# A change to a kernel

A Trainium2 kernel in Tile. Each change is traced through the code before it is run; then its result is given, and at the end why.

## The inputs

From the reference program:

~~~python
kernel_name = 'mk_seq_postln_d2_jaxref_r8_0ca6f2'
~~~

The reference program's inputs, by name, type and shape:

~~~text
L0_attn_x: float32 [8, 512, 128]
L0_attn_W_qkv: float32 [384, 128]
L0_attn_b_qkv: float32 [384]
L0_attn_W_out: float32 [128, 128]
L0_attn_b_out: float32 [128]
L0_ffn_w_gate: float32 [352, 128]
L0_ffn_w_up: float32 [352, 128]
L0_ffn_w_down: float32 [128, 352]
L1_attn_W_qkv: float32 [384, 128]
L1_attn_b_qkv: float32 [384]
L1_attn_W_proj: float32 [128, 128]
L1_attn_b_proj: float32 [128]
L1_ffn_wqkv: float32 [2, 128, 1536]
L1_ffn_q_scale: float32 [2, 64]
L1_ffn_k_scale: float32 [2, 64]
L1_ffn_wo: float32 [2, 512, 128]
L1_ffn_ln_g: float32 [2, 128]
L1_ffn_ln_b: float32 [2, 128]
L1_ffn_w1: float32 [2, 128, 682]
L1_ffn_b1: float32 [2, 682]
L1_ffn_w2: float32 [2, 341, 128]
L1_ffn_b2: float32 [2, 128]
~~~

## The kernel

This version passes the check below.

~~~python
from contextlib import ExitStack
import numpy as np
import concourse.bass as bass
import concourse.tile as tile
from concourse import mybir
from concourse._compat import with_exitstack
F32 = mybir.dt.float32
F32R = mybir.dt.float32r
BF16 = mybir.dt.bfloat16
I32 = mybir.dt.int32
AF = mybir.ActivationFunctionType
ALU = mybir.AluOpType
AX = mybir.AxisListType
PSUM = bass.MemoryType.PSUM
P = 128
B, S, D = 8, 512, 128
NT = S // P
G = 4
LN_EPS = 1e-5
C_ID, C_TRI, C_SEL, C_MASK0, C_MASK, C_ROT = 0, 128, 256, 512, 640, 768
C_ALL = C_ROT + 4 * NT * 64
W_Q, W_K, W_V, W_O, W_ALL = 0, 128, 256, 384, 512
NI = 352
F_ALL = 2 * 3 * P + NI
I_CH = [(0, 128), (128, 128), (256, 96)]
HID = 341
H_CH = [(0, 128), (128, 128), (256, 85)]
HEADS, DH, INNER = 8, 64, 512
@with_exitstack
def body(ctx, tc, x, consts, rows, wa0, wa1, acols, bo, wf, wqkv, wo, w1, w2, cols, b2r, qs, ks, out):
    nc = tc.nc
    outer = ctx.enter_context(tc.tile_pool(name="outer", bufs=1))
    xn = outer.tile([P, B * NT, D], F32, name="xn")
    xs = outer.tile([P, B * NT, D], F32, name="xs")
    cst = outer.tile([P, C_ROT], F32, name="cst")
    acol = outer.tile([P, 2, 4], F32, name="acol")
    rowq = outer.tile([16, S], F32R, name="rowq")
    rowk = outer.tile([17, S], F32R, name="rowk")
    sel = outer.tile([P, 2 * P], BF16, name="sel")
    tri = outer.tile([P, P], BF16, name="tri")
    wa = [outer.tile([P, W_ALL], F32, name=f"wa{i}") for i in range(2)]
    wqkv_s = outer.tile([P, 2, 3 * INNER], F32, name="wqkv_s")
    wo_s = outer.tile([P, 2, 4, D], F32, name="wo_s")
    w1_s = outer.tile([P, 2, 2 * HID], F32, name="w1_s")
    w2_s = outer.tile([P, 2, 3, D], F32, name="w2_s")
    cols_s = outer.tile([P, 2, 8], F32, name="cols_s")
    stats = outer.tile([P, B * NT, 2], F32, name="stats")
    xv = x.rearrange("b (c p) d -> p b c d", p=P)
    nc.sync.dma_start(out=cst[:, 0:C_MASK0], in_=consts[:, 0:C_MASK0])
    nc.sync.dma_start(out=xn[:, 0:NT, :], in_=xv[:, 0])
    nc.scalar.dma_start(out=wa[0], in_=wa0)
    nc.scalar.dma_start(out=acol, in_=acols)
    half = outer.tile([P, NT], F32, name="half")
    nc.vector.memset(half, -0.5)
    ident = cst[:, C_ID : C_ID + P]
    nc.vector.tensor_copy(sel, cst[:, C_SEL : C_SEL + 2 * P])
    nc.vector.tensor_copy(tri, cst[:, C_TRI : C_TRI + P])
    with tc.tile_pool(name="rw", bufs=1) as once:
        raw = once.tile([17, 2, S], F32, name="raw")
        nc.scalar.dma_start(out=raw, in_=rows)
        nc.vector.tensor_copy(rowq, raw[0:16, 0, :])
        nc.vector.tensor_copy(rowk, raw[:, 1, :])
    held = lambda **k: tc.keep_in_program_order(nc.sync.dma_start(**k))
    def load_late():
        for b in range(1, B):
            held(out=xn[:, b * NT : (b + 1) * NT, :], in_=xv[:, b])
        held(out=cst[:, C_MASK0:C_ROT], in_=consts[:, C_MASK0:C_ROT])
        held(out=wa[1], in_=wa1)
        held(out=wqkv_s, in_=wqkv.rearrange("l p f -> p l f"))
        held(out=wo_s, in_=wo.rearrange("l (c p) d -> p l c d", p=P))
        held(out=w1_s, in_=w1.rearrange("l p f -> p l f"))
        held(out=w2_s, in_=w2.rearrange("l (c p) d -> p l c d", p=P))
        held(out=cols_s, in_=cols)
    def add_and_stats(pool, ps, base, b, c0, n):
        i0 = b * NT + c0
        nc.vector.tensor_tensor(xs[:, i0 : i0 + n, :], ps, base[:, i0 : i0 + n, :], ALU.add)
        bn = pool.tile([P, n, 6], F32, tag="bn", name="bn", bufs=2)
        for c in range(n):
            nc.vector.bn_stats(bn[:, c, :], xs[:, i0 + c, :])
        for c in range(n):
            nc.vector.bn_aggr(stats[:, i0 + c, :], bn[:, c, :])
    def layernorm(pool, b, on_act=False):
        r = pool.tile([P, NT], F32, tag="rstd", name="rstd", bufs=2)
        nc.gpsimd.tensor_scalar_add(r, stats[:, b * NT : (b + 1) * NT, 1], LN_EPS)
        nc.gpsimd.tensor_tensor(r, r, half, ALU.pow)
        if on_act:
            m = pool.tile([P, NT], F32, tag="mr", name="mr", bufs=2)
            nc.gpsimd.tensor_tensor(m, stats[:, b * NT : (b + 1) * NT, 0], r, ALU.mult)
            nc.gpsimd.tensor_scalar_mul(m, m, -1.0)
            for c in range(NT):
                i = b * NT + c
                nc.scalar.activation(xn[:, i, :], xs[:, i, :], AF.Identity, bias=m[:, c : c + 1], scale=r[:, c : c + 1])
            return
        for c in range(NT):
            i = b * NT + c
            nc.gpsimd.tensor_scalar(
                xn[:, i, :], xs[:, i, :], stats[:, i, 0:1], r[:, c : c + 1], ALU.subtract, ALU.mult
            )
    def attention(li, alibi, qs_, ks_, late=None):
        w, col = wa[li], acol[:, li]
        mm = lambda *a, **k: tc.keep_in_program_order(nc.tensor.matmul(*a, **k))
        tr = lambda *a, **k: tc.keep_in_program_order(nc.tensor.transpose(*a, **k))
        with ExitStack() as st:
            pool = lambda name, bufs, **k: st.enter_context(tc.tile_pool(name=f"{name}{li}", bufs=bufs, **k))
            const, work = pool("ac", 1), pool("aw", 2)
            dram = pool("ad", 2, space=bass.MemoryType.DRAM)
            p_s, p_t, p_av = pool("as", 2, space=PSUM), pool("at", 3, space=PSUM), pool("aav", 1, space=PSUM)
            bank = lambda name: p_t.tile([P, S], F32, tag="t", name=name)
            bvb = const.tile([P, P], F32, name="bvb")
            nc.vector.tensor_copy(bvb, col[:, 3:4].broadcast_to([P, P]))
            crow = const.tile([P, P], F32, name="crow")
            nc.scalar.dma_start(out=crow, in_=bo[li].partition_broadcast(P))
            qb = const.tile([P, 1], F32, name="qb")
            nc.vector.tensor_tensor(qb, col[:, 0:1], col[:, 1:2], ALU.mult)
            va = []
            for i in range(2):
                v = const.tile([P, NT, 16, 32], F32, name=f"va{i}")
                nc.gpsimd.memset(v, 0.0)
                nc.gpsimd.memset(v[:, :, :, 8:9], 1.0)
                va.append(v)
            def begin_x(b, h):
                ps = bank("xt_ps")
                for c in range(NT):
                    tr(ps[:, c * P : (c + 1) * P], xn[:, b * NT + c, :], ident)
                h["xT"] = work.tile([P, S], F32, tag="xT", name="xT", bufs=1)
                nc.scalar.copy(h["xT"], ps)
            def begin_qk(b, h, n):
                ps = bank("qk_ps")
                mm(ps, lhsT=w[:, n * P : (n + 1) * P], rhs=h["xT"], start=True, stop=True)
                t = work.tile([P, S], F32, tag=f"x{n}", name="x", bufs=1)
                if n == 0:
                    nc.scalar.activation(t, ps, AF.Identity, bias=qb, scale=col[:, 0:1])
                else:
                    nc.scalar.activation(t, ps, AF.Identity, bias=col[:, 2:3])
                parts = work.tile([P, 2, S], F32R, tag=f"hl{n}", name="parts", bufs=1)
                hi, lo = parts[:, 0, :], parts[:, 1, :]
                nc.gpsimd.tensor_copy(hi, t)
                nc.gpsimd.tensor_tensor(lo, t, hi.bitcast(F32), ALU.subtract)
                far = dram.tile([2, 2, 64, S], F32R, tag=f"far{n}", name="far")
                for j in range(2):
                    nc.sync.dma_start(
                        out=far[j].bitcast(F32).rearrange("a c t -> c a t"), in_=parts[64 * j : 64 * j + 64].bitcast(F32)
                    )
                h["far", n] = far
            def load_qk(b, h, n, part):
                dst, pp = (qs_, ks_)[n][b % 2], slice(4 * part, 4 * part + 4)
                for j in range(2):
                    both = h["far", n][j].bitcast(F32).rearrange("a (p d) t -> a d p t", d=8)
                    for r in range(4):
                        at = 64 * j + 8 * r
                        nc.sync.dma_start(
                            out=dst[at : at + 8, pp].bitcast(F32), in_=both[r // 2 if n == 0 else r % 2][:, pp]
                        )
            def begin_v(b, h):
                h["o"] = work.tile([P, NT, P], F32, tag="o", name="o", bufs=3)
                ps = bank("v_ps").rearrange("p (c d) -> p c d", c=NT)
                for c in range(NT):
                    mm(ps[:, c, :], lhsT=h["xT"][:, c * P : (c + 1) * P], rhs=w[:, W_V : W_V + P], start=True, stop=True)
                nc.scalar.copy(va[b % 2][:, :, :, 0:8], ps.rearrange("p c (h d) -> p c h d", d=8))
            def with_bias(b):
                for c in range(NT):
                    nc.gpsimd.tensor_tensor(xs[:, b * NT + c, :], xn[:, b * NT + c, :], crow, ALU.add)
            def corrected(ps, lo, at, stop):
                for a in range(2):
                    for j in range(2):
                        r = slice(64 * j, 64 * j + 64)
                        mm(
                            ps[j][:, lo + 64 * a : lo + 64 * a + 64], lhsT=sel[r, a * P : (a + 1) * P],
                            rhs=tri[r, at : at + 64], start=False, stop=stop and a == 1, skip_group_check=True,
                        )
            def step(u, i, v, k):
                if u:
                    blk, pp = i // 2, i % 2
                    p, lo = 2 * u["g"] + pp, (i // 2) * P
                    q, kk = qs_[u["b"] % 2], ks_[u["b"] % 2]
                    both = p_s.tile([P, 2, S], F32, tag="s", name="s_ps")
                    ps = [both[:, j, :] for j in range(2)]
                    for j in range(2):
                        r = slice(64 * j, 64 * j + 63)
                        mm(
                            ps[j], lhsT=q[r, p, lo : lo + P], rhs=kk[r, p, :], start=True, stop=not alibi,
                            skip_group_check=True,
                        )
                    if alibi:
                        corrected(ps, lo, 0, True)
                if v:
                    vp, vlo = 2 * v["g"] + k % 2, (k // 2) * P
                    q, kk = qs_[v["b"] % 2], ks_[v["b"] % 2]
                    ts = [bank("t_ps") for j in range(2)]
                    for j in range(2):
                        r = slice(64 * j, 64 * j + 64)
                        mm(
                            ts[j], lhsT=kk[r, vp, vlo : vlo + P], rhs=q[r, vp, :], start=True, stop=not alibi,
                            skip_group_check=True,
                        )
                if u:
                    if i == 0:
                        u["m"] = work.tile([P, 2, 2, NT], F32, tag="m", name="m")
                    nc.vector.tensor_reduce(u["m"][:, :, pp, blk], both, AX.X, ALU.max)
                if v:
                    if alibi:
                        corrected(ts, vlo, 64, True)
                    for j in range(2):
                        e = work.tile([P, S], F32, tag="e", name="e", bufs=13)
                        nc.scalar.activation(e, ts[j], AF.Exp, scale=float(SLOPES[2 * vp + j]) if alibi else 1.0)
                        v["e"].append(e)
            def shift(u):
                ps = bank("m_ps")[0:16, 0:P]
                tr(ps, u["m"].rearrange("p j a c -> p (j a c)"), ident)
                mt = work.tile([16, P], F32R, tag="mt", name="mt")
                nc.scalar.copy(mt, ps)
                q, g = qs_[u["b"] % 2], u["g"]
                for j in range(2):
                    at = 64 * j + 63
                    nc.gpsimd.dma_start(
                        out=q[at : at + 1, 2 * g : 2 * g + 2, :].bitcast(F32).rearrange("o a (c t) -> o (a c) t", t=P),
                        in_=mt[8 * j : 8 * j + 8, :].bitcast(F32),
                    )
            def values(u, blk):
                if blk == 0:
                    u["av"] = p_av.tile([P, S], F32, tag="av", name="av")
                for r in range(4):
                    mm(
                        u["av"][32 * r : 32 * r + 32, :], lhsT=va[u["b"] % 2][:, blk, 4 * u["g"] + r, :],
                        rhs=u["e"][4 * blk + r], start=(blk == 0), stop=(blk == NT - 1),
                    )
                if blk == NT - 1:
                    u["avs"] = work.tile([P, S], F32, tag="avs", name="avs")
                    nc.scalar.copy(u["avs"], u["av"])
            def divide(u):
                ps = bank("o_ps").rearrange("p (n r c) -> p n r c", n=NT, r=4)
                for c in range(NT):
                    tr(ps[:, c, :, :].rearrange("p r c -> p (r c)"), u["avs"][:, c * P : (c + 1) * P], ident)
                den = work.tile([P, NT, 4], F32, tag="den", name="den")
                nc.vector.reciprocal(den, ps[:, :, :, 8])
                g = u["g"]
                nc.vector.tensor_tensor(
                    u["h"]["o"][:, :, g * 32 : (g + 1) * 32].rearrange("p c (r d) -> p c r d", d=8),
                    ps[:, :, :, 0:8],
                    den.unsqueeze(3).broadcast_to([P, NT, 4, 8]),
                    ALU.mult,
                )
                u["e"] = u["av"] = u["avs"] = None
            def end_o(h):
                ps = bank("ot_ps")
                for c in range(NT):
                    tr(ps[:, c * P : (c + 1) * P], h["o"][:, c, :], ident)
                h["oT"] = work.tile([P, S], F32, tag="oT", name="oT", bufs=1)
                nc.scalar.copy(h["oT"], ps)
            def end_y(b, h):
                ps = bank("y_ps").rearrange("p (c d) -> p c d", c=NT)
                for c in range(NT):
                    mm(
                        ps[:, c, :], lhsT=h["oT"][:, c * P : (c + 1) * P], rhs=w[:, W_O : W_O + P], start=True, stop=True
                    )
                add_and_stats(work, ps, xs, b, 0, NT)
                layernorm(work, b)
            LAG, NU = 16, 2 * NT
            todo = {}
            later = lambda s, f, *a: todo.setdefault(s, []).append((f, a))
            batch, units = [{} for _ in range(B)], []
            for n in range(B * G):
                b, g = divmod(n, G)
                units.append({"b": b, "g": g, "h": batch[b], "e": []})
                s, z = n * NU, n * NU + LAG
                later(s + 9, shift, units[n])
                later(z + 12, divide, units[n])
                for blk in range(NT):
                    later(z + 2 * blk + 4, values, units[n], blk)
                if g == 0 and b + 1 < B:
                    early = max(s - 10, 1)
                    later(early, begin_x, b + 1, batch[b + 1])
                    later(early + 2, begin_qk, b + 1, batch[b + 1], 0)
                    later(early + 4, begin_qk, b + 1, batch[b + 1], 1)
                    for part in range(2):
                        for j in range(2):
                            later(s + 6 + 12 * part + 2 * j, load_qk, b + 1, batch[b + 1], j, part)
                    later(s + 20, begin_v, b + 1, batch[b + 1])
                    later(s + 20, with_bias, b + 1)
                if g == G - 1:
                    later(z + 15, end_o, batch[b])
                    later(z + 18, end_y, b, batch[b])
            begin_x(0, batch[0])
            begin_qk(0, batch[0], 0)
            begin_qk(0, batch[0], 1)
            for part in range(2):
                for j in range(2):
                    load_qk(0, batch[0], j, part)
            begin_v(0, batch[0])
            ps = bank("c_ps")[:, 0:P]
            mm(ps, lhsT=bvb, rhs=w[:, W_O : W_O + P], start=True, stop=True)
            nc.vector.tensor_tensor(crow, ps, crow, ALU.add)
            with_bias(0)
            if late:
                late()
            for s in range(B * G * NU + LAG + 20):
                n, i = divmod(s, NU)
                m, k = divmod(s - LAG, NU)
                step(units[n] if n < B * G else None, i, units[m] if 0 <= m < B * G else None, k)
                for f, a in todo.pop(s, []):
                    f(*a)
            assert not todo
    def ffn0():
        with ExitStack() as st:
            pool = lambda name, bufs, **k: st.enter_context(tc.tile_pool(name=f"f{name}", bufs=bufs, **k))
            const, work = pool("c", 1), pool("w", 2)
            p_g, p_t = pool("g", 2, space=PSUM), pool("t", 4, space=PSUM)
            def quantized(src, n, tag):
                nb = n // 16
                blocks = lambda t: t.rearrange("p (n k) -> p n k", k=16)
                over = lambda t: t.unsqueeze(2).broadcast_to([P, nb, 16])
                tile_ = lambda name, w: work.tile([P, w], F32, tag=f"{name}{tag}", name=name)
                sc, inv, y, m = tile_("sc", nb), tile_("inv", nb), tile_("y", n), tile_("m", n)
                nc.vector.tensor_reduce(sc, blocks(src), AX.X, ALU.max, apply_absolute_value=True)
                nc.vector.tensor_scalar(sc, sc, float(np.float32(1.0) / np.float32(6.0)), 1e-12, ALU.mult, ALU.max)
                nc.vector.reciprocal(inv, sc)
                nc.vector.tensor_scalar_mul(inv, inv, 1.0 - 2.0**-23)
                nc.gpsimd.tensor_tensor(blocks(y), blocks(src), over(inv), ALU.mult)
                nc.vector.tensor_single_scalar(m.bitcast(I32), y.bitcast(I32), 0x7F800000, ALU.bitwise_and)
                nc.vector.tensor_scalar(m, m, 1.0, 1.5 * 2.0**22, ALU.max, ALU.mult)
                nc.vector.tensor_tensor(y, y, m, ALU.add)
                nc.vector.tensor_tensor(y, y, m, ALU.subtract)
                nc.gpsimd.tensor_tensor(blocks(y), blocks(y), over(sc), ALU.mult)
                return y
            wgu = const.tile([P, 2, NI], F32, name="wgu")
            wd = const.tile([P, 3, D], F32, name="wd")
            wraw = const.tile([P, F_ALL], F32, name="wraw")
            nc.sync.dma_start(out=wraw, in_=wf)
            for j in range(2):
                wq = quantized(wraw[:, j * 3 * P : (j + 1) * 3 * P], 3 * P, "w")
                ps = p_t.tile([P, 3 * P], F32, tag="tr", name="w_ps")
                for c in range(3):
                    nc.tensor.transpose(ps[:, c * P : (c + 1) * P], wq[:, c * P : (c + 1) * P], ident)
                nc.scalar.copy(wgu[:, j, :], ps[:, 0:NI])
            wq = quantized(wraw[:, 6 * P : F_ALL], NI, "w")
            ps = p_t.tile([P, 3, P], F32, tag="tr", name="wd_ps")
            for c, (at, n) in enumerate(I_CH):
                nc.tensor.transpose(ps[0:n, c, :], wq[:, at : at + n], ident)
            for c, (at, n) in enumerate(I_CH):
                nc.scalar.copy(wd[0:n, c, :], ps[0:n, c, :])
            def begin(b):
                return quantized(xn[:, b * NT : (b + 1) * NT, :].rearrange("p c d -> p (c d)"), S, "x")
            def gated(b, xq):
                ps = p_t.tile([P, S], F32, tag="tr", name="xq_ps")
                for c in range(NT):
                    nc.tensor.transpose(ps[:, c * P : (c + 1) * P], xq[:, c * P : (c + 1) * P], ident)
                xqT = work.tile([P, S], F32, tag="xqT", name="xqT")
                nc.scalar.copy(xqT, ps)
                hq = []
                for half in range(2):
                    h = work.tile([P, 2, NI], F32, tag="h", name="h")
                    for t in range(2):
                        c = 2 * half + t
                        gp = p_g.tile([P, NI], F32, tag="g", name="gp")
                        up = p_g.tile([P, NI], F32, tag="u", name="up")
                        for j, ps in enumerate((gp, up)):
                            nc.tensor.matmul(
                                ps, lhsT=xqT[:, c * P : (c + 1) * P], rhs=wgu[:, j, :], start=True, stop=True
                            )
                        si = work.tile([P, NI], F32, tag="si", name="si")
                        nc.scalar.activation(si, gp, AF.Silu)
                        nc.vector.tensor_tensor(h[:, t, :], up, si, ALU.mult)
                    hq.append(quantized(h.rearrange("p t i -> p (t i)"), 2 * NI, "h"))
                return hq
            def down(b, hq):
                for half in range(2):
                    hT = work.tile([P, 3, 2, P], F32, tag="hT", name="hT")
                    for c, (at, n) in enumerate(I_CH):
                        ps = p_t.tile([P, 2, P], F32, tag="tr", name="hq_ps")
                        for t in range(2):
                            nc.tensor.transpose(ps[0:n, t, :], hq[half][:, t * NI + at : t * NI + at + n], ident)
                        nc.scalar.copy(hT[0:n, c], ps[0:n])
                    yp = p_t.tile([P, 2, D], F32, tag="tr", name="yp")
                    for t in range(2):
                        for c, (at, n) in enumerate(I_CH):
                            nc.tensor.matmul(
                                yp[:, t, :], lhsT=hT[0:n, c, t, :], rhs=wd[0:n, c, :], start=(c == 0), stop=(c == 2)
                            )
                    add_and_stats(work, yp, xn, b, 2 * half, 2)
                layernorm(work, b, on_act=True)
            xq = begin(0)
            before = None
            for b in range(B):
                hq = gated(b, xq)
                if b + 1 < B:
                    xq = begin(b + 1)
                if before:
                    down(*before)
                before = (b, hq)
            down(*before)
    def ffn1():
        mm = lambda *a, **k: tc.keep_in_program_order(nc.tensor.matmul(*a, **k))
        tr = lambda *a, **k: tc.keep_in_program_order(nc.tensor.transpose(*a, **k))
        act = lambda *a, **k: tc.keep_in_program_order(nc.scalar.activation(*a, **k))
        copy = lambda *a: tc.keep_in_program_order(nc.scalar.copy(*a))
        with ExitStack() as st:
            pool = lambda name, bufs, **k: st.enter_context(tc.tile_pool(name=f"l{name}", bufs=bufs, **k))
            const = pool("c", 1)
            p_qk, p_s, p_b = pool("q", 1, space=PSUM), pool("s", 1, space=PSUM), pool("b", 4, space=PSUM)
            bank = lambda name: p_b.tile([P, S], F32, tag="b", name=name)
            tiles = lambda t: t.rearrange("p (c d) -> p c d", c=NT)
            heads = lambda t: t.rearrange("p (h d) -> p h d", h=HEADS)
            PAD, K = 64, 2 * B
            tab = const.tile([P, 2, 2, 2, NT, DH], F32, name="tab")
            identb = const.tile([P, P], BF16, name="identb")
            nc.vector.tensor_copy(identb, ident)
            mask = const.tile([P, 2, 4, P], BF16, name="mask")
            for i, at in enumerate((C_MASK0, C_MASK)):
                nc.vector.tensor_copy(mask[:, i], cst[:, at : at + P].unsqueeze(1).broadcast_to([P, 4, P]))
            b2 = const.tile([P, 2, D], F32, name="b2")
            for l in range(2):
                nc.sync.dma_start(out=b2[:, l, :], in_=b2r[l].partition_broadcast(P))
            kTs = []
            for i in range(2):
                t = const.tile([P, 4, PAD + S], F32, name=f"kT{i}")
                nc.gpsimd.memset(t[:, :, 0:PAD], 0.0)
                kTs.append(t)
            with tc.tile_pool(name="lr", bufs=1) as once:
                rot = once.tile([P, 4, NT, DH], F32, name="rot")
                nc.sync.dma_start(out=rot.rearrange("p a c d -> p (a c d)"), in_=consts[:, C_ROT:C_ALL])
                sc = once.tile([P, 2, 2, DH], F32, name="sc")
                for l in range(2):
                    nc.sync.dma_start(out=sc[:, l, 0, :], in_=qs[l].partition_broadcast(P))
                    nc.sync.dma_start(out=sc[:, l, 1, :], in_=ks[l].partition_broadcast(P))
                for l in range(2):
                    for n in range(2):
                        s = lambda a, z: sc[:, l, n, a:z].unsqueeze(1).broadcast_to([P, NT, z - a])
                        for k, a, z, by in ((0, 0, 64, (0, 64)), (1, 0, 32, (32, 64)), (1, 32, 64, (0, 32))):
                            nc.gpsimd.tensor_tensor(
                                tab[:, l, n, k, :, a:z], rot[:, 2 * n + k, :, a:z], s(*by), ALU.mult
                            )
            ps = bank("b1_ps")
            for l in range(2):
                for j in range(2):
                    for c, (at, n) in enumerate(H_CH):
                        i = 6 * l + 3 * j + c
                        w = w1_s[:, l, j * HID + at : j * HID + at + n]
                        mm(ps[0:n, i : i + 1], lhsT=w, rhs=cols_s[:, l, 7:8], start=True, stop=True)
                        nc.vector.tensor_tensor(
                            cols_s[0:n, l, 3 * j + c : 3 * j + c + 1], ps[0:n, i : i + 1],
                            cols_s[0:n, l, 3 * j + c : 3 * j + c + 1], ALU.add,
                        )
            for l in range(2):
                nc.gpsimd.tensor_scalar_mul(w1_s[:, l, :], w1_s[:, l, :], cols_s[:, l, 6:7])
            work = pool("w", 2)
            item = [{} for _ in range(K)]
            chunk = [{} for _ in range(NT * K)]
            def shifted(src, name):
                h = work.tile([P, NT, D], F32, tag=name, name=name, bufs=1)
                nc.gpsimd.memset(h[0:1, 0, 64:128], 0.0)
                for at, n in ((0, 112), (112, 15)):
                    nc.sync.dma_start(out=h[at + 1 : at + 1 + n, :, 64:128], in_=src[at : at + n, :, 64:128])
                nc.sync.dma_start(out=h[0:1, 1:NT, 64:128], in_=src[P - 1 : P, 0 : NT - 1, 64:128])
                nc.sync.dma_start(out=h[:, :, 0:64], in_=src[:, :, 0:64])
                return h
            def transposed(src, name, bufs):
                ps = bank(name)
                for c in range(NT):
                    tr(ps[:, c * P : (c + 1) * P], src[:, c, :], ident)
                t = work.tile([P, S], F32, tag=name, name=name, bufs=bufs)
                copy(t, ps)
                return t
            def rows_of(k):
                return slice((k % B) * NT, (k % B + 1) * NT)
            def proj(k, c, h):
                l = k // B
                if c == 0:
                    item[k]["ss"] = work.tile([P, NT, 2 * HEADS], F32, tag="ss", name="ss")
                ps = p_qk.tile([P, 2, INNER], F32, tag="qk", name="qk_ps")
                for n in range(2):
                    mm(
                        ps[:, n, :], lhsT=item[k]["hT"][:, c * P : (c + 1) * P],
                        rhs=wqkv_s[:, l, n * INNER : (n + 1) * INNER], start=True, stop=True,
                    )
                sq = work.tile([P, 2 * INNER], F32, tag="sq", name="sq", bufs=1)
                act(sq, ps.rearrange("p n f -> p (n f)"), AF.Square)
                r = work.tile([P, 2, INNER], F32, tag="r", name="r", bufs=6)
                t2 = work.tile([P, 2, INNER], F32, tag="t2", name="t2")
                for n in range(2):
                    cos, sin = (tab[:, l, n, i, c, :] for i in range(2))
                    nc.vector.tensor_tensor(
                        heads(r[:, n]), heads(ps[:, n]), cos.unsqueeze(1).broadcast_to([P, HEADS, DH]), ALU.mult
                    )
                    for a in (0, 32):
                        nc.vector.tensor_tensor(
                            heads(t2[:, n])[:, :, a : a + 32], heads(ps[:, n])[:, :, 32 - a : 64 - a],
                            sin[:, a : a + 32].unsqueeze(1).broadcast_to([P, HEADS, 32]), ALU.mult,
                        )
                nc.vector.tensor_reduce(
                    item[k]["ss"][:, c, :], sq.rearrange("p (h d) -> p h d", d=DH), AX.X, ALU.add
                )
                nc.gpsimd.tensor_tensor(r, r, t2, ALU.add)
                h["r"] = r
                if c == NT - 1:
                    inverse_root(k)
            def inverse_root(k):
                ss = item[k]["ss"].rearrange("p c h -> p (c h)")
                y, t = (work.tile([P, NT * 2 * HEADS], F32, tag=n, name=n) for n in ("nrm", "nt"))
                nc.vector.tensor_scalar_max(ss, ss, 1e-24)
                nc.vector.tensor_single_scalar(y.bitcast(I32), ss.bitcast(I32), 1, ALU.logical_shift_right)
                nc.vector.tensor_single_scalar(y.bitcast(I32), y.bitcast(I32), 0x7FFFFFFF, ALU.bitwise_xor)
                nc.vector.tensor_scalar_mul(y, y, 1.8352575e-20)
                for i in range(3):
                    nc.vector.scalar_tensor_tensor(t, ss, -0.5, y, ALU.mult, ALU.mult)
                    nc.vector.tensor_tensor(t, t, y, ALU.mult)
                    nc.vector.scalar_tensor_tensor(y, t, 1.5, y, ALU.add, ALU.mult)
                item[k]["nrm"] = y.rearrange("p (c n h) -> p c n h", c=NT, n=2)
            def k_norm(k, c, h):
                r = h["r"]
                nc.gpsimd.tensor_tensor(
                    heads(r[:, 1]), heads(r[:, 1]), item[k]["nrm"][:, c, 1, :].unsqueeze(2).broadcast_to([P, HEADS, DH]),
                    ALU.mult,
                )
            def operands(k, c, h):
                r = h.pop("r")
                h["qT"] = work.tile([P, 4, P], F32, tag="qT", name="qT")
                for n, dst in ((0, h["qT"]), (1, kTs[k % 2][:, :, PAD + c * P : PAD + (c + 1) * P])):
                    ps = tiles(bank("t_ps"))
                    for i in range(4):
                        tr(ps[:, i, :], r[:, n, i * P : (i + 1) * P], ident)
                    copy(dst, ps)
            def scores(k, c, h):
                kT, qT = kTs[k % 2], h.pop("qT")
                sp = [p_s.tile([P, 4, P], F32, tag=f"s{s}", name="sp") for s in range(2)]
                for s in range(2):
                    mm(sp[s], lhsT=identb, rhs=mask[:, min(c, 1)], start=True, stop=False, skip_group_check=True)
                for pr in range(4):
                    for s in range(2):
                        r = slice(64 * s, 64 * s + 64)
                        for w in range(2):
                            at = c * P + 64 * w
                            mm(
                                sp[s][64 * w : 64 * w + 64, pr, :], lhsT=qT[r, pr, 64 * w : 64 * w + 64],
                                rhs=kT[r, pr, at : at + P], start=False, stop=pr == 3 and w == 1, skip_group_check=True,
                            )
                m = work.tile([P, 2, 4], F32, tag="m", name="m")
                for s in range(2):
                    nc.vector.tensor_reduce(m[:, s, :], sp[s], AX.X, ALU.max)
                nq = item[k]["nrm"][:, c, 0, :].rearrange("p (r s) -> p s r", s=2)
                nc.vector.scalar_tensor_tensor(m, m, -1.0, nq, ALU.mult, ALU.mult)
                v_of(k, c, h)
                pw = work.tile([P, 2, 4, P], F32, tag="pw", name="pw", bufs=3)
                den = work.tile([P, 2, 4], F32, tag="den", name="den")
                for s in range(2):
                    for pr in range(4):
                        act(
                            pw[:, s, pr, :], sp[s][:, pr, :], AF.Exp, bias=m[:, s, pr : pr + 1],
                            scale=nq[:, s, pr : pr + 1], accum_out=den[:, s, pr : pr + 1],
                        )
                nc.vector.reciprocal(den, den)
                nc.gpsimd.tensor_tensor(
                    pw.rearrange("p s r k -> p (s r) k"), pw.rearrange("p s r k -> p (s r) k"),
                    den.rearrange("p s r -> p (s r)").unsqueeze(2).broadcast_to([P, HEADS, P]), ALU.mult,
                )
                h["pw"] = pw
            def v_of(k, c, h):
                ps = bank("v_ps")
                mm(
                    ps, lhsT=item[k]["hT"][:, c * P : (c + 1) * P],
                    rhs=wqkv_s[:, k // B, 2 * INNER : 3 * INNER], start=True, stop=True,
                )
                v = work.tile([P, INNER], F32, tag="v", name="v", bufs=4)
                even = work.tile([P, INNER], F32, tag="ve", name="ve", bufs=4)
                copy(v, ps)
                if c == 0:
                    nc.gpsimd.memset(even[0:64], 0.0)
                else:
                    nc.sync.dma_start(out=even[0:64], in_=item[k]["v"][64:128])
                nc.sync.dma_start(out=even[64:128], in_=v[0:64])
                item[k]["v"] = v
                h["v"] = (even, v)
            def weights_T(k, c, h):
                pw = h.pop("pw")
                h["pT"] = work.tile([P, 2, 4, P], F32, tag="pT", name="pT")
                for s in range(2):
                    ps = tiles(bank("p_ps"))
                    for pr in range(4):
                        tr(ps[:, pr, :], pw[:, s, pr, :], ident)
                    nc.vector.tensor_copy(h["pT"][:, s], ps)
            def values(k, c, h):
                v, pT = h.pop("v"), h.pop("pT")
                ps = tiles(bank("o_ps"))
                for pr in range(4):
                    for w in range(2):
                        for s in range(2):
                            n = 2 * pr + s
                            mm(
                                ps[64 * s : 64 * s + 64, pr, 64 * w : 64 * w + 64],
                                lhsT=v[w][:, n * DH : (n + 1) * DH], rhs=pT[:, s, pr, 64 * w : 64 * w + 64],
                                start=True, stop=True,
                            )
                h["oT"] = work.tile([P, 4, P], F32, tag="oT", name="oT")
                nc.vector.tensor_copy(h["oT"], ps)
            def sums(j, z):
                ps, adds = bank("y_ps"), []
                if 0 <= j < LAST:
                    (k, c), oT = divmod(j, NT), chunk[j].pop("oT")
                    for i in range(4):
                        mm(ps[:, 0:D], lhsT=oT[:, i, :], rhs=wo_s[:, k // B, i, :], start=(i == 0), stop=(i == 3))
                    adds.append((ps[:, 0:D], (k % B) * NT + c, xs if k >= B else xn))
                if 0 <= z < LAST:
                    (k, c), u = divmod(z, NT), item[z // NT]["u"]
                    for i, (at, n) in enumerate(H_CH):
                        mm(
                            ps[:, D : 2 * D], lhsT=u[0:n, i, c * P : (c + 1) * P], rhs=w2_s[0:n, k // B, i, :],
                            start=(i == 0), stop=(i == 2),
                        )
                    adds.append((ps[:, D : 2 * D], (k % B) * NT + c, xs))
                for y, i, to in adds:
                    nc.vector.tensor_tensor(xs[:, i, :], y, to[:, i, :], ALU.add)
                if z >= B * NT and z % NT == NT - 1:
                    finished(z // NT - B)
            def normed(k):
                l, h = k // B, shifted(xs[:, rows_of(k), :], "hn")
                x = xs[:, rows_of(k), :]
                st_ = work.tile([P, NT, 2], F32, tag="st", name="st")
                bn = work.tile([P, NT, 6], F32, tag="bnh", name="bnh")
                for c in range(NT):
                    nc.vector.bn_stats(bn[:, c, :], h[:, c, :])
                for c in range(NT):
                    nc.vector.bn_aggr(st_[:, c, :], bn[:, c, :])
                r = work.tile([P, NT], F32, tag="rh", name="rh")
                nc.gpsimd.tensor_scalar_add(r, st_[:, :, 1], LN_EPS)
                nc.gpsimd.tensor_tensor(r, r, half, ALU.pow)
                for c in range(NT):
                    nc.gpsimd.tensor_scalar(
                        h[:, c, :], h[:, c, :], st_[:, c, 0:1], r[:, c : c + 1], ALU.subtract, ALU.mult
                    )
                nc.gpsimd.tensor_tensor(x, x, b2[:, l, :].unsqueeze(1).broadcast_to([P, NT, D]), ALU.add)
                if l:
                    nc.gpsimd.tensor_tensor(x, x, xn[:, rows_of(k), :], ALU.add)
                item[k]["hn"] = h
            def normed_T(k):
                item[k]["nT"] = transposed(item[k].pop("hn"), "nT", 1)
            def geglu(k):
                l, nT = k // B, item[k]["nT"]
                u = work.tile([P, 3, S], F32, tag="u", name="u", bufs=1)
                for c, (at, n) in enumerate(H_CH):
                    gp, ap = bank("gp"), bank("ap")
                    for ps, o in ((gp, HID), (ap, 0)):
                        mm(ps[0:n], lhsT=w1_s[:, l, o + at : o + at + n], rhs=nT, start=True, stop=True)
                    act(u[0:n, c, :], gp[0:n], AF.Gelu, bias=cols_s[0:n, l, 3 + c : 4 + c])
                    nc.vector.scalar_tensor_tensor(
                        u[0:n, c, :], ap[0:n], cols_s[0:n, l, c : c + 1], u[0:n, c, :], ALU.add, ALU.mult
                    )
                item[k]["u"] = u
            def finished(b):
                bn = work.tile([P, NT, 6], F32, tag="bnf", name="bnf")
                for c in range(NT):
                    nc.vector.bn_stats(bn[:, c, :], xs[:, b * NT + c, :])
                for c in range(NT):
                    nc.vector.bn_aggr(stats[:, b * NT + c, :], bn[:, c, :])
                layernorm(work, b)
                nc.sync.dma_start(out=ov[:, b], in_=xn[:, b * NT : (b + 1) * NT, :])
            ov = out.rearrange("b (c p) d -> p b c d", p=P)
            def load(k):
                item[k]["h"] = shifted((xs if k >= B else xn)[:, rows_of(k), :], "hq")
            def load_T(k):
                item[k]["hT"] = transposed(item[k].pop("h"), "hT", 3)
            LAST = NT * K
            def at_(j, f):
                if 0 <= j < LAST:
                    f(*divmod(j, NT), chunk[j])
            load(0)
            load_T(0)
            for t in range(LAST + 15):
                k, c = divmod(t, NT)
                if c == 1 and k + 1 < K:
                    load(k + 1)
                at_(t - 5, operands)
                at_(t - 4, k_norm)
                at_(t - 7, weights_T)
                at_(t, proj)
                if c == 1 and 0 <= k - 3 < K:
                    normed_T(k - 3)
                at_(t - 5, scores)
                sums(t - 8, t - 15)
                at_(t - 7, values)
                if c == 3:
                    if k + 1 < K:
                        load_T(k + 1)
                    if 0 <= k - 2 < K:
                        normed(k - 2)
                if c == 2 and 0 <= k - 3 < K:
                    geglu(k - 3)
    with tc.tile_pool(name="ops", bufs=1) as ops:
        qs_, ks_ = ([ops.tile([P, 8, S], F32R, name=f"{n}{i}") for i in range(2)] for n in "qk")
        for i in range(2):
            nc.vector.memset(qs_[i].bitcast(F32), 0.0)
            nc.gpsimd.memset(ks_[i].bitcast(F32), 0.0)
        def constant_rows(i, start):
            for j in range(2):
                for t, at, src in ((ks_[i], 63, rowk[16:17]), (qs_[i], 32, rowq), (ks_[i], 32, rowk[0:16])):
                    n = src.shape[0]
                    start(
                        out=t[64 * j + at : 64 * j + at + n].bitcast(F32),
                        in_=src.bitcast(F32).unsqueeze(1).broadcast_to([n, 8, S]),
                    )
        def first_late():
            constant_rows(1, held)
            load_late()
        constant_rows(0, nc.sync.dma_start)
        attention(0, True, qs_, ks_, first_late)
        for i in range(2):
            for j in range(2):
                nc.gpsimd.memset(ks_[i][64 * j + 32 : 64 * j + 48].bitcast(F32), 0.0)
        ffn0()
        attention(1, False, qs_, ks_)
    ffn1()
SLOPES = np.power(np.float32(2.0), np.float32(8.0) * np.arange(0, -16, -1, dtype=np.float32) / np.float32(16)).astype(
    np.float32
)
def _constants():
    p, f = np.arange(P)[:, None], np.arange(P)[None, :]
    c = np.zeros((P, C_ALL), np.float32)
    c[:, C_ID : C_ID + P] = p == f
    i = p % 64
    c[:, C_TRI : C_TRI + 64] = -2.0 * np.maximum(f[:, 0:64] - i, 0)
    c[:, C_TRI + 64 : C_TRI + P] = -2.0 * np.maximum(i - f[:, 0:64], 0)
    for a in range(2):
        c[:, C_SEL + a * P : C_SEL + (a + 1) * P] = f == 64 * a + i
    seen = (f >= i) & (f <= i + 64)
    c[:, C_MASK : C_MASK + P] = np.where(seen, 0.0, -1e30)
    c[:, C_MASK0 : C_MASK0 + P] = np.where(seen & ((p >= 64) | (f >= 64)), 0.0, -1e30)
    half = np.arange(0, DH, 2, dtype=np.float32)
    inv_freq = np.float32(1.0) / np.float32(10000.0) ** (half / np.float32(DH))
    t = np.arange(S, dtype=np.float32)
    freqs = (t[:, None] * inv_freq[None, :]).astype(np.float64)
    base = (half + np.float32(0.4 * DH)) / np.float32(1.4 * DH)
    power = (t - S // 2) / np.float32(32.0)
    scale = base.astype(np.float64)[None, :] ** power.astype(np.float64)[:, None]
    cos, sin = np.cos(freqs), np.sin(freqs)
    for n, sc in enumerate((8.0 * scale, 1.0 / scale)):
        for k, (a, z) in enumerate(((cos, cos), (-sin, sin))):
            tab = np.concatenate([a * sc, z * sc], 1).reshape(NT, P, DH).transpose(1, 0, 2)
            at = C_ROT + (2 * n + k) * NT * DH
            c[:, at : at + NT * DH] = tab.reshape(P, NT * DH)
    at, blk = np.arange(S) - S // 2, np.arange(S) // 64
    rows = np.zeros((17, 2, S), np.float32)
    for n in range(8):
        sign = np.where(blk <= n, 1.0, -1.0)
        rows[n, 0], rows[8 + n, 0] = blk == n, (blk == n) * at
        rows[n, 1], rows[8 + n, 1] = sign * at, -sign
    rows[16, 1] = -1.0
    return c, rows
def _attention_layout(w_qkv, b_qkv, w_out):
    order = np.arange(P).reshape(8, 2, 8).transpose(1, 0, 2).reshape(-1)
    w = np.zeros((P, W_ALL), np.float32)
    w[:, W_Q : W_Q + P] = w_qkv[0:P][order].T
    w[:, W_K : W_K + P] = w_qkv[P : 2 * P][order].T
    w[:, W_V : W_V + P] = w_qkv[2 * P :].T
    w[:, W_O : W_O + P] = w_out.T
    c = np.zeros((P, 4), np.float32)
    c[:, 1], c[:, 2], c[:, 3] = b_qkv[0:P][order], b_qkv[P : 2 * P][order], b_qkv[2 * P :]
    return w, c, order // 8
def kernel(**inputs):
    import concourse.bacc as _bacc
    from concourse.bass_utils import run_bass_kernel_spmd as _run
    a = {k: np.ascontiguousarray(v) for k, v in inputs.items()}
    consts, dist = _constants()
    wa, acols = [], []
    for l, out_w in ((0, "L0_attn_W_out"), (1, "L1_attn_W_proj")):
        w, c, head = _attention_layout(a[f"L{l}_attn_W_qkv"], a[f"L{l}_attn_b_qkv"], a[out_w])
        c[:, 0] = 8.0**-0.5 / (SLOPES[head] if l == 0 else 1.0)
        wa.append(w)
        acols.append(c)
    wf = np.zeros((P, F_ALL), np.float32)
    for n, name in enumerate(("L0_ffn_w_gate", "L0_ffn_w_up")):
        for c, (at, rows) in enumerate(I_CH):
            wf[0:rows, (3 * n + c) * P : (3 * n + c + 1) * P] = a[name][at : at + rows]
    wf[:, 6 * P :] = a["L0_ffn_w_down"]
    w2 = np.zeros((2, 3 * P, D), np.float32)
    w2[:, 0:HID] = a["L1_ffn_w2"]
    cols = np.zeros((P, 2, 8), np.float32)
    for half in range(2):
        for c, (at, n) in enumerate(H_CH):
            cols[0:n, :, 3 * half + c] = a["L1_ffn_b1"][:, half * HID + at : half * HID + at + n].T
    for n, name in enumerate(("L1_ffn_ln_g", "L1_ffn_ln_b")):
        cols[:, :, 6 + n] = a[name].T
    given = {
        "x": a["L0_attn_x"], "consts": consts, "rows": dist, "wa0": wa[0], "wa1": wa[1],
        "acols": np.stack(acols, 1), "bo": np.stack([a["L0_attn_b_out"], a["L1_attn_b_proj"]]),
        "wf": wf, "wqkv": a["L1_ffn_wqkv"], "wo": a["L1_ffn_wo"], "w1": a["L1_ffn_w1"], "w2": w2,
        "cols": cols, "b2r": a["L1_ffn_b2"], "qs": a["L1_ffn_q_scale"], "ks": a["L1_ffn_k_scale"],
    }
    given = {f"in_{k}": np.ascontiguousarray(v) for k, v in given.items()}
    nc = _bacc.Bacc("TRN2", target_bir_lowering=False, num_devices=1)
    args = [nc.dram_tensor(k, v.shape, mybir.dt.from_np(v.dtype), kind="ExternalInput").ap() for k, v in given.items()]
    args.append(nc.dram_tensor("out", (B, S, D), F32, kind="ExternalOutput").ap())
    with tile.TileContext(nc) as tc:
        body(tc, *args)
    r = _run(nc, [given], core_ids=[0])
    return r.results[0]["out"]
~~~

## The check

Each version is built for the chip and then run in the instruction-level simulator with its race detector on. The run must end, and the outputs must be finite and agree with the reference within bounds. A version can fail by a data race, a semaphore race, a deadlock, NaN or inf, wrong values, a read of memory that it has not written, or a refusal by the build. The simulator fills memory that was never written with NaN and refuses most reads of bytes that still belong to an earlier tile. Tile gives a tile its slot at its first write; tiles of one tag take their slots in the order in which the code first writes them, while other ready work may be reordered; a deadlock over slots is found when the kernel is built.

## Change 1, to the kernel above

~~~diff
--- before.py
+++ after.py
@@ -216,15 +216,16 @@
                         out=q[at : at + 1, 2 * g : 2 * g + 2, :].bitcast(F32).rearrange("o a (c t) -> o (a c) t", t=P),
                         in_=mt[8 * j : 8 * j + 8, :].bitcast(F32),
                     )
-            def values(u, blk):
-                if blk == 0:
+            def values(u, blk, part):
+                if blk == 0 and part == 0:
                     u["av"] = p_av.tile([P, S], F32, tag="av", name="av")
+                at = slice(part * S // 2, (part + 1) * S // 2)
                 for r in range(4):
                     mm(
-                        u["av"][32 * r : 32 * r + 32, :], lhsT=va[u["b"] % 2][:, blk, 4 * u["g"] + r, :],
-                        rhs=u["e"][4 * blk + r], start=(blk == 0), stop=(blk == NT - 1),
-                    )
-                if blk == NT - 1:
+                        u["av"][32 * r : 32 * r + 32, at], lhsT=va[u["b"] % 2][:, blk, 4 * u["g"] + r, :],
+                        rhs=u["e"][4 * blk + r][:, at], start=(blk == 0), stop=(blk == NT - 1), skip_group_check=True,
+                    )
+                if blk == NT - 1 and part == 1:
                     u["avs"] = work.tile([P, S], F32, tag="avs", name="avs")
                     nc.scalar.copy(u["avs"], u["av"])
             def divide(u):
@@ -266,7 +267,8 @@
                 later(s + 9, shift, units[n])
                 later(z + 12, divide, units[n])
                 for blk in range(NT):
-                    later(z + 2 * blk + 4, values, units[n], blk)
+                    for part in range(2):
+                        later(z + 2 * blk + 3 + part, values, units[n], blk, part)
                 if g == 0 and b + 1 < B:
                     early = max(s - 10, 1)
                     later(early, begin_x, b + 1, batch[b + 1])
@@ -634,7 +636,7 @@
                 item[k]["nT"] = transposed(item[k].pop("hn"), "nT", 1)
             def geglu(k):
                 l, nT = k // B, item[k]["nT"]
-                u = work.tile([P, 3, S], F32, tag="u", name="u", bufs=1)
+                u = work.tile([P, 3, S], F32, tag="u", name="u", bufs=2)
                 for c, (at, n) in enumerate(H_CH):
                     gp, ap = bank("gp"), bank("ap")
                     for ps, o in ((gp, HID), (ap, 0)):
@@ -673,16 +675,15 @@
                 at_(t, proj)
                 if c == 1 and 0 <= k - 3 < K:
                     normed_T(k - 3)
+                if c == 2 and 0 <= k - 3 < K:
+                    geglu(k - 3)
+                if c == 3 and k + 1 < K:
+                    load_T(k + 1)
                 at_(t - 5, scores)
                 sums(t - 8, t - 15)
                 at_(t - 7, values)
-                if c == 3:
-                    if k + 1 < K:
-                        load_T(k + 1)
-                    if 0 <= k - 2 < K:
-                        normed(k - 2)
-                if c == 2 and 0 <= k - 3 < K:
-                    geglu(k - 3)
+                if c == 3 and 0 <= k - 2 < K:
+                    normed(k - 2)
     with tc.tile_pool(name="ops", bufs=1) as ops:
         qs_, ks_ = ([ops.tile([P, 8, S], F32R, name=f"{n}{i}") for i in range(2)] for n in "qk")
         for i in range(2):
~~~

### Trace

1. The hunks, in order.
- `values` gains `part`. `u["av"]` (pool `aav`, bufs=1, [128, 512] fp32, one PSUM bank) is allocated at blk 0, part 0. Each matmul writes columns `at` = 0:256 or 256:512. `start=(blk == 0)` and `stop=(blk == NT - 1)` are unchanged, and `skip_group_check=True` is added. The `avs` copy runs at blk 3, part 1.
- Schedule: `values` moves from step `z + 2*blk + 4` to steps `z + 2*blk + 3 + part`. This touches the list `u["e"]` and tag `e` (bufs=13).
- `geglu`: tag `u` goes from bufs=1 to bufs=2, in SBUF pool `lw`.
- `ffn1` loop: `geglu(k - 3)` and `load_T(k + 1)` move ahead of `scores`, `sums` and `values`. This touches tags `u`, `hT`, `nT`, `hq` and PSUM tag `b` (4 slots). `normed` stays last.

2. Do the `e` tiles exist when `values` reads them? `step` at `s = z + k` appends two tiles, so after step z+k the list holds 2(k+1) entries. `step` runs before `todo.pop(s, [])`.
- blk 0, part 0 at z+3 needs indices 0..3, which were appended at z and z+1.
- blk 3, part 0 at z+9 needs 12..15, appended by z+7.
- blk 3, part 1 runs at z+10, and `divide` at z+12 reads `u["avs"]`, which is set at z+10.
Every index is present, and `u["e"] = ... = None` comes after the last use.

3. Slots of tag `e`. The last read of block blk's tiles is part 1 at z+2blk+4, the same step as before the change. Tiles 0..3 are freed after step z+4. Tile 13 takes the 14th allocation at step z+6, and its predecessor in the ring was last read at z+4. Tiles 12..15 of a unit are last read at z+10. Their slots are needed again 13 tiles later, at index 25, step z+12. The release precedes the reuse in the kept matmul order.

4. Slot of `av`. Unit n allocates at z+3 and is evacuated by `nc.scalar.copy(u["avs"], u["av"])` at z+10. Unit n+1 has z' = z+8 and first writes at z'+3 = z+11. The single slot is released one step before its next first write, so no cycle forms.

5. Shapes. The output is [32, 256] at partitions 32r, `lhsT` is [128, 32] and `rhs` is [128, 256], all fp32. The output is 1 KiB per partition, inside one 2 KiB bank. The operands are legal for TensorE.

6. Question: can two accumulation groups stay open in the same bank and quadrant? Both parts write the bank of `av`, and row r writes quadrant r in both. The Trainium skill, page "PSUM — Partial Sum Buffer", states that a first matmul clears the written-bits of the whole 2 KiB bank on the quadrants it writes, whichever columns it addresses. A later matmul without the flag adds where the bit is set and overwrites where it is clear. `mm` wraps each matmul in `tc.keep_in_program_order`, and the same page states that matmuls start and complete in program order. The trace below is for quadrant 0 of unit 0, with z = 16. A and B denote columns 0:256 and 256:512.
- Step 19, blk 0, part 0, `start=True`: all bits cleared, A = a0, bits of A set.
- Step 20, blk 0, part 1, `start=True`: all bits cleared again, including those of A. B = b0, bits of B set. A keeps a0 with its bits clear.
- Step 21, blk 1, part 0, `start=False`: the bits of A are clear, so A = a1 and a0 is lost. Bits of A are set.
- Step 22, blk 1, part 1: B = b0 + b1.
- Steps 23 to 26: A = a1 + a2 + a3, B = b0 + b1 + b2 + b3.
Queries 0..255 lose key block 0 (keys 0..127) in every quadrant, in all 32 units of both layers. `skip_group_check=True` turns off the group check on these matmuls, and the simulator follows the written-bits.

7. Does the loss give NaN or inf? Column 8 of `va` is 1.0, so row 8 of each quadrant is the softmax denominator, and it loses block 0 as well. `nc.vector.reciprocal(den, ps[:, :, :, 8])` gives inf if every remaining exponential is zero.
- Layer 0 has a distance penalty. The largest slope is `SLOPES[0]` = 2^0 = 1. For query 0 the nearest surviving key is 128, so the weight is about exp(−128 + δ), where δ is the score of that key less the row maximum. exp(−128) ≈ 2.6e−56 lies below the smallest fp32 subnormal, 1.4e−45 ≈ exp(−103.3).
- The sign needs a check. For a key block later than or equal to n, `sign` is −1 when `blk > n`, and the rows contribute sign·at_k − sign·at_q = −(k − q). For earlier keys they give k − q < 0. The bias is therefore −|q − k|, and `tri` corrects the diagonal block.
- The exponent is `scale=SLOPES[...]` times (score − max). Row 63 of k is −1 against the maximum placed in row 63 of q by `shift`. The maximum covers all 512 keys and sits near the diagonal.
- Head 0 is j = 0, vp = 0, slope 1. Queries 0 to about 20 have all keys 128..511 at distance 108 or more, so each exponential underflows to 0.0 unless the content scores lift the exponent above about −103.3. The input scale is not printed, but query 0 would need δ above +24.
- The denominator for those queries is then exactly 0 and the numerator is 0. The reciprocal gives inf, and `ps[:, :, :, 0:8]` times `den` gives 0·inf = NaN in `h["o"]`. A denominator below about 3e−39 also overflows the reciprocal, which widens the affected range to queries up to about 39.
- The NaN flows through `end_o` and `end_y` into `xs` for batch 0, starting at `divide` of unit 0, step 28.

8. Tag `u` with `geglu` moved earlier. `geglu(k - 3)` runs at t = 4k+2, and `sums` there has z = 4k−13 = 4(k−4)+3, the last read of `item[k-4]["u"]`. The new write now precedes that read, so two tiles are live, and bufs=2 covers them. `item[k-5]["u"]` was last read at t = 4k−2, so a third tile is never needed. The first read of `item[k-3]["u"]` is at z = 4(k−3), t = 4k+3, after its write. `nT` is written at c == 1, one step before.

9. SBUF growth is 3·512·4 = 6144 bytes per partition.
- `outer`: 32768 + 3072 + 4096 + 768 + 4096 + 12288 + 4096 + 5456 + 3072 + about 400, roughly 70.1 KB.
- `lc`: 8192 + 256 + 2048 + 1024 + 18432, roughly 30 KB.
- `lw`: hq 2048, hn 2048, hT 6144, nT 2048, sq 4096, r 24576, t2 8192, qT 4096, pw 12288, v 8192, ve 8192, pT 8192, oT 4096, u 12288, small tiles about 2500, roughly 109 KB.
- The total is about 209.1 KB against about 212,992 usable bytes. The margin is near 3.9 KB before padding of the small tiles, so it fits narrowly.

10. `load_T(k + 1)` at t = 4k+3 writes `hT` (bufs=3). `v_of` at t−5 = 4(k−1)+2 reads item k−1, and `proj` reads item k. Item k−2 was last read at t = 4k. Three tiles are live in three slots. `hq` is loaded at c == 1, before this read. Each `b` bank is evacuated by an instruction that follows its matmuls within the same function, and `geglu` holds at most two banks per chunk, so the four slots do not close a cycle.

11. Weighing. The build should pass, with the narrow SBUF margin as the remaining risk. The cleared bits of step 6 occur on every schedule. In layer 0, head 0, the lost block empties the denominator for the first queries, so inf and NaN appear at the first `divide`, before any final comparison of values. The forecast is NaN or inf, with finite wrong values second if the exponentials stayed above zero.

Verdict before the run: it produces NaN or inf (chance of passing: 2 in 100).

### Result

The version produced NaN or inf.

~~~text
NonfiniteError: den_781 has 264 nonfinite elements, 1.611328125%
~~~

## Trying a fix

Step 6 found it: `start=(blk == 0)` also fires for part 1 and clears part 0's written-bits. `den_781`, likely a `den` of `divide`, shows its 264 nonfinite elements as step 7 describes. While the groups of both parts are open in one bank and quadrant, only the first matmul there may carry `start`.

~~~diff
--- before.py
+++ after.py
@@ -224,5 +224,6 @@
                     mm(
                         u["av"][32 * r : 32 * r + 32, at], lhsT=va[u["b"] % 2][:, blk, 4 * u["g"] + r, :],
-                        rhs=u["e"][4 * blk + r][:, at], start=(blk == 0), stop=(blk == NT - 1), skip_group_check=True,
+                        rhs=u["e"][4 * blk + r][:, at], start=(blk == 0 and part == 0), stop=(blk == NT - 1),
+                        skip_group_check=True,
                     )
                 if blk == NT - 1 and part == 1:
~~~

Part 0 of block 0 clears the bits of its whole bank and quadrant and sets those of columns 0:256. Part 1 then finds clear bits on 256:512 and overwrites; blocks 1 to 3 add in both halves. No tile or byte is added. The risks are a refusal of the first unflagged write into columns 256:512, and a fault of the reordered `ffn1` loop that the early stop hid; steps 8 and 10 speak against the latter. Chance of passing: 90 in 100.

The patched version passed the check.

The run confirms the patch under the simulator's written-bits and race detector; the patched version was not run on a chip. It cures the fault: with `start=(blk == 0 and part == 0)` part 1 no longer clears part 0's bits. It adds no order and gives up no part of the change. The try's 264 are not distinct entries of the tile, if the report counts the operand as read: 264 is 1.611328125% of 16384, while `den` in `divide` holds 128·4·4 = 2048 values and its view broadcast to `[P, NT, 4, 8]` holds 16384. Each value then counts eight times, so 33 reciprocals were nonfinite. The forecast's worry about the reordered `ffn1` loop did not come true, though no run tested that hunk alone.

## Why change 1 failed

The Trainium skill, page "PSUM — Partial Sum Buffer", gives the deciding rule: of two groups open in one bank and quadrant, only the first matmul issued there may clear the bits, and the later group, on disjoint columns, overwrites because it finds them clear. Before the change each quadrant held one group over all 512 columns, so one flag was right. By that page a chip loses the partial sum with no error, so a chip would be harmed too (not run).

The trace in hindsight. One phrase in step 7 is wrong: "later than or equal to n" includes the query's own block, where `sign` is +1 and the rows give k − q, which `tri` then corrects; the bias −|q − k| stands. One figure in step 9 is off: "small tiles about 2500" recounts to 2176 bytes before padding, so the total is 208,704 and the margin about 4,100 bytes.

Step 7 rested on the unprinted input scale, and step 6 read the effect of `skip_group_check=True` from its name. The first run bears both out: the simulator raised no group check error on these matmuls and a `den` tile became nonfinite. The flow of NaN into `xs` was not seen in a run. The patched version keeps the `u`, `geglu` and `load_T` edits, and its pass agrees with steps 8 to 10 for the simulator.

To carry over. When accumulation groups share one PSUM bank and quadrant, as after a split by columns, list the `start` flags per bank and quadrant in issue order; only the first matmul there may carry one while another group is open. If the lost term feeds a denominator, compute whether the remainder overflows the reciprocal.
